# xDeepFM forward pass: embedding gather, two-layer CIN, MLP and linear terms

A Trainium2 kernel in raw Bass, and a series of changes to it. Each change is traced through the code, then its result is given.

The gpsimd engine gathers 104 blocks of embedding rows into `emb`, then splits the MLP weights, which arrive in twelve pieces through `wpiece`, into high and low parts, and at the end packs embeddings into the same buffers. The interaction network runs over 16 pairs of 512-column chunks: the tensor engine forms sums, first-layer outputs, 13 spread tiles and 13 accumulating steps of two matmuls per pair, the scalar engine applies squares and sigmoids, and the vector engine forms products and adds results into `acc1` and `acc2`. During the last pair the tensor engine transposes the packed embeddings into `stage` for the MLP. Buffers such as `x`, `xk`, `res1` and `res2` alternate by pair parity. Explicit semaphore counts, written in terms of the pair index `i`, order the engines, and three layers of tanh plus a row of weighted sums finish the output.

## The inputs

The reference program's inputs, by name, type and shape:

~~~text
r_dense: float32 [512, 13]
r_sparse: int32 [512, 26]
L0_rec_tables: float32 [26, 1250, 32]
L0_rec_lin_sparse_w: float32 [26, 1250]
L0_rec_lin_dense_w: float32 [13]
L0_rec_conv1_w: float32 [128, 676]
L0_rec_conv1_b: float32 [128]
L0_rec_conv2_w: float32 [128, 1664]
L0_rec_conv2_b: float32 [128]
L0_rec_cin_w: float32 [128, 1]
L0_rec_cin_b: float32 [1]
L0_rec_W1: float32 [845, 1024]
L0_rec_b1: float32 [1024]
L0_rec_W2: float32 [1024, 512]
L0_rec_b2: float32 [512]
L0_rec_W3: float32 [512, 256]
L0_rec_b3: float32 [256]
L0_rec_deep_w: float32 [256, 1]
L0_rec_deep_b: float32 [1]
L0_rec_bias: float32 [1]
~~~

## The kernel

This version passes the check below.

~~~python
from contextlib import ExitStack
import concourse.bass as bass
from concourse import mybir
F32 = mybir.dt.float32
F32R = mybir.dt.float32r
BF16 = mybir.dt.bfloat16
I32 = mybir.dt.int32
U32 = mybir.dt.uint32
ALU = mybir.AluOpType
ACT = mybir.ActivationFunctionType
AX = mybir.AxisListType
P = 128
B, M, V, E, ND = 512, 26, 1250, 32, 13
BT = B // P
ROW = E + 1
HALF = 64
CH = 512
NPAIR = B * E // (2 * CH)
GP = NPAIR // BT
DP = E // GP
NPR = M * (M + 1) // 2
UT = 3
UK = NPR // UT
T2 = M * HALF // P
XR = 3 * M
D1, D2, D3 = 1024, 512, 256
K1 = 7
K1_LAST = M * E + ND - (K1 - 1) * P
EMB_LAST = M * E - (K1 - 1) * P
K2, K3 = D1 // P, D2 // P
WP = 1024
C_B1, C_B2, C_B3, C_DEEP, C_CB1, C_CB2, C_CIN1, C_CIN2, C_AUX, C_END = 0, 8, 12, 14, 16, 17, 18, 19, 20, 21
def build(nc, idx, idx_base, table, dense_t, w1a, w1b, w1_fix, w2, mlp1, mlp2, mlp3, small, sel1, sel2,
          ident, ident_bf, out):
    with ExitStack() as ctx:
        def sb(name, shape, dt=F32):
            return ctx.enter_context(nc.sbuf_tensor(name, shape, dt))
        def ps(name, shape, dt=F32):
            return ctx.enter_context(nc.psum_tensor(name, shape, dt))
        def sem(name):
            return ctx.enter_context(nc.semaphore(name))
        small_sb = sb("small_sb", [P, C_END])
        sel1_sb = sb("sel1_sb", [XR, UT, UK], BF16)
        sel2_sb = sb("sel2_sb", [XR, T2, P], BF16)
        ident_sb = sb("ident_sb", [P, P])
        identb_sb = sb("identb_sb", [P, P], BF16)
        w1_hi = sb("w1_hi", [UK, UT, P], F32R)
        w1_lo = sb("w1_lo", [UK, UT, P], F32R)
        w2_sb = sb("w2_sb", [P, T2, HALF])
        m1_hi = sb("m1_hi", [P, K1, D1], F32R)
        m1_lo = sb("m1_lo", [P, K1, D1], F32R)
        m2_hi = sb("m2_hi", [P, K2, D2], F32R)
        m2_lo = sb("m2_lo", [P, K2, D2], F32R)
        m3_hi = sb("m3_hi", [P, K3, D3], F32R)
        m3_lo = sb("m3_lo", [P, K3, D3], F32R)
        rows = sb("rows", [P, BT, M], U32)
        emb = sb("emb", [P, BT, M, ROW])
        res1 = [sb(f"res1_{k}", [P, CH]) for k in range(2)]
        res2 = [sb(f"res2_{k}", [P, CH]) for k in range(2)]
        with ExitStack() as sums_of_d:
            acc1 = sums_of_d.enter_context(nc.sbuf_tensor("acc1", [P, BT, CH], F32))
            acc2 = sums_of_d.enter_context(nc.sbuf_tensor("acc2", [P, BT + 1, CH], F32))
        h1_lo = sb("h1_lo", [P, 2 * BT + 1, CH], F32R)[:, 0:K2, :]
        aux = sb("aux", [P, B])
        lin = sb("lin", [P, BT])
        with ExitStack() as early:
            idx_sb = early.enter_context(nc.sbuf_tensor("idx_sb", [P, BT, M], I32))
            base_sb = early.enter_context(nc.sbuf_tensor("base_sb", [P, BT, M], I32))
            wrap = early.enter_context(nc.sbuf_tensor("wrap", [P, BT, M], F32))
            inside = early.enter_context(nc.sbuf_tensor("inside", [P, BT, M], F32))
            clamped = early.enter_context(nc.sbuf_tensor("clamped", [P, BT, M], F32))
            w1a_sb = early.enter_context(nc.sbuf_tensor("w1a_sb", [UK, UT, P], F32))
            w1b_sb = early.enter_context(nc.sbuf_tensor("w1b_sb", [UK, UT, P], F32))
            fix_sb = early.enter_context(nc.sbuf_tensor("fix_sb", [UK, UT, M], F32))
        prod = [sb(f"prod{k}", [P, 2, CH]) for k in range(2)]
        with ExitStack() as cin:
            rest = cin.enter_context(nc.sbuf_tensor("rest", [P, M, E], F32))
            parts = cin.enter_context(nc.sbuf_tensor("parts", [P, E, 3, M], BF16))
            sq = cin.enter_context(nc.sbuf_tensor("sq", [UK, UT, CH], F32))
            sq_hi = cin.enter_context(nc.sbuf_tensor("sq_hi", [UK, UT, CH], F32R))
            sq_lo = cin.enter_context(nc.sbuf_tensor("sq_lo", [UK, UT, CH], F32R))
            x = [cin.enter_context(nc.sbuf_tensor(f"x{k}", [XR, 2 * CH], BF16)) for k in range(2)]
            xk = [cin.enter_context(nc.sbuf_tensor(f"xk{k}", [P, 2, CH], F32)) for k in range(2)]
            wpiece = [cin.enter_context(nc.sbuf_tensor(f"wpiece{k}", [P, WP], F32)) for k in range(2)]
        xt_hi = sb("xt_hi", [P, K1, B], F32R)
        xt_lo = sb("xt_lo", [P, K1, B], F32R)
        h1_hi = sb("h1_hi", [P, K2, B], F32R)
        packed = [w[:, 0:B].rearrange("p (t n) -> p t n", t=BT) for w in wpiece]
        h2_hi, h2_lo = xt_hi, xt_lo
        hf = [prod[0][:, k, :] for k in range(2)]
        h3 = prod[1]
        fold1 = res1[0][:, :].rearrange("p (t b) -> p t b", t=BT)
        fold2 = res1[1][:, :].rearrange("p (t b) -> p t b", t=BT)
        row_sb = res2[0][0:1, :]
        spread = [ps(f"spread{k}", [P, 2, CH]) for k in range(2)]
        l2out = [ps(f"l2out{k}", [P, CH]) for k in range(2)]
        l1out = ps("l1out", [P, CH])
        stage = ps("stage", [P, CH])
        stage_bf = stage[:, :].bitcast(BF16)
        row_ps = l2out[0]
        idx_in, base_in, small_in = sem("idx_in"), sem("base_in"), sem("small_in")
        w1_in, w2_in, sel_in, ident_in, dense_in = (sem("w1_in"), sem("w2_in"), sem("sel_in"),
                                                    sem("ident_in"), sem("dense_in"))
        piece_in = [sem("piece_in0"), sem("piece_in1")]
        piece_hi, piece_lo = sem("piece_hi"), sem("piece_lo")
        idx_step = sem("idx_step")
        emb_in = sem("emb_in")
        zeroed = sem("zeroed")
        w1_step = sem("w1_step")
        fix_done = sem("fix_done")
        split_step = sem("split_step")
        turned = sem("turned")
        x_ready = sem("x_ready")
        sums_done = sem("sums_done")
        hi_done = sem("hi_done")
        lo_done = sem("lo_done")
        l1_done = sem("l1_done")
        l1_read = sem("l1_read")
        xk_ready = sem("xk_ready")
        spread_done = sem("spread_done")
        prod_done = sem("prod_done")
        main_done = sem("main_done")
        res2_ready = sem("res2_ready")
        add1_done, add2_done = sem("add1_done"), sem("add2_done")
        pack_done = sem("pack_done")
        xt_done, xt_hi_done, xt_lo_done = sem("xt_done"), sem("xt_hi_done"), sem("xt_lo_done")
        dense_split = sem("dense_split")
        mlp_done = sem("mlp_done")
        tanh_done, h_hi_done, h_lo_done = sem("tanh_done"), sem("h_hi_done"), sem("h_lo_done")
        fold_step = sem("fold_step")
        row_done, row_read, out_done = sem("row_done"), sem("row_read"), sem("out_done")
        NTILE = NPAIR * T2
        PIECES = K1 + K2 // 2 + 1
        ROWS_IN = 16 * M
        MLP_BANKS = [l1out, stage]
        MT = [D1 // P, D2 // P, D3 // P]
        HT = sum(MT)
        def slot(g, t):
            return g * T2 + t
        block = ctx.enter_context(nc.Block())
        @block.sync
        def _(sp):
            sp.dma_start(idx_sb[:, :, :], idx.rearrange("(t p) m -> p t m", p=P)).then_inc(idx_in, 16)
            sp.dma_start(base_sb[:, :, :], idx_base).then_inc(base_in, 16)
            sp.dma_start(w1a_sb[:, :, :], w1a).then_inc(w1_in, 16)
            sp.dma_start(w1b_sb[:, :, :], w1b).then_inc(w1_in, 16)
            sp.dma_start(fix_sb[:, :, :], w1_fix).then_inc(w1_in, 16)
            sp.dma_start(identb_sb[:, :], ident_bf).then_inc(ident_in, 16)
            sp.dma_start(ident_sb[:, :], ident).then_inc(ident_in, 16)
            sp.dma_start(sel1_sb[:, :, :], sel1).then_inc(sel_in, 16)
            sp.dma_start(sel2_sb[:, :, :], sel2).then_inc(sel_in, 16)
            sp.dma_start(small_sb[:, :], small).then_inc(small_in, 16)
            sp.dma_start(w2_sb[:, :, :], w2).then_inc(w2_in, 16)
            sp.wait_ge(zeroed, 1)
            sp.dma_start(aux[EMB_LAST:EMB_LAST + ND, :], dense_t).then_inc(dense_in, 16)
            for k in range(PIECES):
                if k >= 2:
                    sp.wait_ge(piece_lo, k - 1)
                if k < K1:
                    n = P if k < K1 - 1 else K1_LAST
                    dst, src = wpiece[k % 2][0:n, :], mlp1[k * P:k * P + n, :]
                elif k < PIECES - 1:
                    j = 2 * (k - K1)
                    dst = wpiece[k % 2][:, :].rearrange("p (k n) -> p k n", k=2)
                    src = mlp2[j * P:(j + 2) * P, :].rearrange("(k p) n -> p k n", p=P)
                else:
                    dst = wpiece[k % 2][:, :].rearrange("p (k n) -> p k n", k=K3)
                    src = mlp3.rearrange("(k p) n -> p k n", p=P)
                sp.dma_start(dst, src).then_inc(piece_in[k % 2], 16)
            sp.wait_ge(row_read, 1)
            sp.dma_start(out.rearrange("(a b) -> a b", a=1), row_sb).then_inc(out_done, 16)
            sp.wait_ge(out_done, 16)
        @block.gpsimd
        def _(pool):
            pool.wait_ge(idx_step, 5)
            for b in range(BT):
                for m in range(M):
                    pool.indirect_dma_start(
                        out=emb[:, b, m, :], out_offset=None, in_=table,
                        in_offset=bass.IndirectOffsetOnAxis(ap=rows[:, b, m:m + 1], axis=0),
                    ).then_inc(emb_in, 16)
                pool.wait_ge(emb_in, ROWS_IN * (b + 1))
            for k in range(PIECES):
                n = K1_LAST if k == K1 - 1 else P
                if k < K1:
                    hi, lo = m1_hi[0:n, k, :], m1_lo[0:n, k, :]
                elif k < PIECES - 1:
                    j = 2 * (k - K1)
                    hi = m2_hi[:, j:j + 2, :].rearrange("p k n -> p (k n)")
                    lo = m2_lo[:, j:j + 2, :].rearrange("p k n -> p (k n)")
                else:
                    hi = m3_hi[:, :, :].rearrange("p k n -> p (k n)")
                    lo = m3_lo[:, :, :].rearrange("p k n -> p (k n)")
                pool.wait_ge(piece_in[k % 2], 16 * (k // 2 + 1))
                nc.gpsimd.tensor_copy(hi, wpiece[k % 2][0:n, :]).then_inc(piece_hi, 1)
                pool.wait_ge(piece_hi, k + 1)
                nc.gpsimd.tensor_tensor(lo, wpiece[k % 2][0:n, :], hi.bitcast(F32),
                                        ALU.subtract).then_inc(piece_lo, 1)
            pool.wait_ge(piece_lo, PIECES)
            for k in range(K1):
                n = (P if k < K1 - 1 else EMB_LAST) // E
                if k >= 2:
                    pool.wait_ge(xt_done, k - 1)
                nc.gpsimd.tensor_copy(packed[k % 2][:, :, 0:n * E].rearrange("p t (m d) -> p t m d", d=E),
                                      emb[:, :, 4 * k:4 * k + n, 0:E]).then_inc(pack_done, 1)
        @block.tensor
        def _(pe):
            def turn(g):
                for d in range(DP):
                    mm = nc.tensor.transpose(stage_bf[0:XR, d * P:(d + 1) * P],
                                             parts[:, g * DP + d, :, :].rearrange("p a m -> p (a m)"),
                                             identb_sb[:, :])
                mm.then_inc(turned, 1)
            def sums(c, u, chunk, xp):
                if c + u > 0:
                    pe.wait_ge(hi_done, UT * chunk + u)
                nc.tensor.matmul(stage[0:UK, :], sel1_sb[:, u, :], xp[:, c * CH:(c + 1) * CH],
                                 start=True, stop=True).then_inc(sums_done, 1)
            def layer1(chunk):
                pe.wait_ge(lo_done, chunk + 1)
                if not (isinstance(chunk, int) and chunk == 0):
                    pe.wait_ge(l1_read, chunk)
                k = 0
                for u in range(UT):
                    for w, s in ((w1_hi, sq_hi), (w1_lo, sq_hi), (w1_hi, sq_lo)):
                        mm = nc.tensor.matmul(l1out[:, :], w[:, u, :], s[:, u, :],
                                              start=(k == 0), stop=(k == 3 * UT - 1))
                        k += 1
                mm.then_inc(l1_done, 1)
            def spread_tile(t, k, xp):
                for c in range(2):
                    mm = nc.tensor.matmul(spread[k % 2][:, c, :], sel2_sb[:, t, :],
                                          xp[:, c * CH:(c + 1) * CH], start=True, stop=True)
                mm.then_inc(spread_done, 1)
            def main(t, k, lo):
                for c in range(2):
                    mm = nc.tensor.matmul(lo[c * HALF:(c + 1) * HALF, :], w2_sb[:, t, :],
                                          prod[k % 2][:, c, :], start=(t == 0), stop=(t == T2 - 1))
                mm.then_inc(main_done, 1)
            def turn_embeddings(k):
                if k:
                    pe.wait_ge(xt_lo_done, k)
                pe.wait_ge(pack_done, k + 1)
                n = P if k < K1 - 1 else EMB_LAST
                for b in range(BT):
                    mm = nc.tensor.transpose(stage[0:n, b * P:(b + 1) * P],
                                             packed[k % 2][:, b, 0:n], ident_sb[:, :])
                mm.then_inc(xt_done, 1)
            def pairs(b, last):
                for g in range(GP):
                    i = b * GP + g
                    end = last and g == GP - 1
                    nxt = x[(g + 1) % 2]
                    for t in range(T2):
                        k = slot(g, t)
                        pe.wait_ge(prod_done, i * T2 + t + 1)
                        main(t, k, l2out[g % 2])
                        if t + 2 < T2:
                            spread_tile(t + 2, k + 2, x[g % 2])
                        elif not end:
                            spread_tile(t + 2 - T2, k + 2, nxt)
                        if end:
                            if t % 2 == 0:
                                if t == 0:
                                    pe.wait_ge(hi_done, UT * 2 * NPAIR)
                                turn_embeddings(t // 2)
                            continue
                        if t == 0:
                            pe.wait_ge(x_ready, i + 2)
                        if t < 3:
                            sums(0, t, 2 * i + 2, nxt)
                        if t == 4:
                            layer1(2 * i + 2)
                        if 5 <= t < 8:
                            sums(1, t - 5, 2 * i + 3, nxt)
                        if t == 9:
                            layer1(2 * i + 3)
                        if t == 10 and not (last and g >= 2):
                            pe.wait_ge(split_step, 4 * (b + (1 if g < 2 else 2)))
                            pe.wait_ge(hi_done, UT * (2 * i + 4))
                            turn((g + 2) % 4)
            pe.wait_ge(w1_in, 48)
            pe.wait_ge(w1_step, 2)
            for u in range(UT):
                mm = nc.tensor.matmul(l1out[0:M, 0:P], fix_sb[:, u, :], w1a_sb[:, u, :],
                                      start=(u == 0), stop=(u == UT - 1))
            mm.then_inc(fix_done, 1)
            pe.wait_ge(ident_in, 32)
            pe.wait_ge(split_step, 4)
            turn(0)
            pe.wait_ge(x_ready, 1)
            turn(1)
            pe.wait_ge(sel_in, 32)
            pe.wait_ge(x_ready, 2)
            for c in range(2):
                for u in range(UT):
                    sums(c, u, c, x[0])
                if c == 0:
                    pe.wait_ge(w1_step, 5)
                layer1(c)
            pe.wait_ge(w2_in, 16)
            spread_tile(0, 0, x[0])
            spread_tile(1, 1, x[0])
            with pe.Fori(0, BT - 1) as b:
                pairs(b, False)
            pairs(BT - 1, True)
            pe.wait_ge(piece_lo, PIECES)
            pe.wait_ge(dense_split, 2)
            pe.wait_ge(xt_lo_done, K1)
            pe.wait_ge(l1_read, 2 * NPAIR)
            n = 0
            for layer, (hi, lo, kt, xh, xl) in enumerate((
                    (m1_hi, m1_lo, K1, xt_hi, xt_lo), (m2_hi, m2_lo, K2, h1_hi, h1_lo),
                    (m3_hi, m3_lo, K3, h2_hi, h2_lo))):
                before = sum(MT[:layer])
                for mt in range(MT[layer]):
                    if n >= 2:
                        pe.wait_ge(tanh_done, n - 1)
                    for k in range(kt):
                        if layer and mt == 0:
                            pe.wait_ge(h_lo_done, before - kt + k + 1)
                        r = K1_LAST if layer == 0 and k == K1 - 1 else P
                        for j, (w, h) in enumerate(((hi, xh), (lo, xh), (hi, xl))):
                            mm = nc.tensor.matmul(MLP_BANKS[n % 2][:, :], w[0:r, k, mt * P:(mt + 1) * P],
                                                  h[0:r, k, :], start=(k == 0 and j == 0),
                                                  stop=(k == kt - 1 and j == 2))
                    mm.then_inc(mlp_done, 1)
                    n += 1
                if layer == 0:
                    pe.wait_ge(fold_step, 6)
                    pe.wait_ge(small_in, 16)
                    pe.wait_ge(dense_in, 16)
                    pe.wait_ge(res2_ready, NPAIR + 1)
                    row = row_ps[0:1, :]
                    nc.tensor.matmul(row, small_sb[:, C_AUX:C_AUX + 1], aux[:, :], start=True, stop=False)
                    for c, f in ((C_CIN1, fold1), (C_CIN2, fold2)):
                        nc.tensor.matmul(row, small_sb[:, c:c + 1], f[:, :, :].rearrange("p t b -> p (t b)"),
                                         start=False, stop=False)
                    for t in range(BT):
                        nc.tensor.matmul(row_ps[0:1, t * P:(t + 1) * P], lin[:, t:t + 1], ident_sb[:, :],
                                         start=False, stop=False, skip_group_check=True)
            for k in range(D3 // P):
                pe.wait_ge(tanh_done, HT - D3 // P + k + 1)
                mm = nc.tensor.matmul(row_ps[0:1, :], small_sb[:, C_DEEP + k:C_DEEP + k + 1], h3[:, k, :],
                                      start=False, stop=(k == D3 // P - 1))
            mm.then_inc(row_done, 1)
        @block.scalar
        def _(act):
            def copy_x(pair, k):
                act.wait_ge(turned, pair + 1)
                nc.scalar.activation(x[k][:, :], stage_bf[0:XR, :], ACT.Copy).then_inc(x_ready, 1)
            def squares(chunk):
                if not (isinstance(chunk, int) and chunk == 0):
                    act.wait_ge(lo_done, chunk)
                    act.wait_ge(l1_done, chunk)
                for u in range(UT):
                    act.wait_ge(sums_done, chunk * UT + u + 1)
                    nc.scalar.activation(sq[:, u, :], stage[0:UK, :], ACT.Square)
                    nc.scalar.activation(sq_hi[:, u, :], stage[0:UK, :], ACT.Square).then_inc(hi_done, 1)
            def sigmoids(c, chunk, k):
                act.wait_ge(l1_done, chunk + 1)
                for q in range(2):
                    nc.scalar.activation(xk[k][q * HALF:(q + 1) * HALF, c, :], l1out[0:HALF, :], ACT.Sigmoid,
                                         bias=small_sb[0:HALF, C_CB1:C_CB1 + 1]).then_inc(xk_ready, 1)
                nc.scalar.activation(res1[k][c * HALF:(c + 1) * HALF, :], l1out[HALF:P, :], ACT.Sigmoid,
                                     bias=small_sb[HALF:P, C_CB1:C_CB1 + 1]).then_inc(l1_read, 1)
            def pairs(b, last):
                for g in range(GP):
                    i = b * GP + g
                    end = last and g == GP - 1
                    if not end:
                        for c in range(2):
                            squares(2 * i + 2 + c)
                            if c == 0:
                                act.wait_ge(prod_done, i * T2 + 1)
                            sigmoids(c, 2 * i + 2 + c, (g + 1) % 2)
                        if not (last and g >= 2):
                            copy_x(i + 2, g % 2)
                    else:
                        for k in range(K1):
                            n = P if k < K1 - 1 else EMB_LAST
                            if k == 0:
                                act.wait_ge(dense_in, 16)
                                nc.scalar.activation(xt_hi[EMB_LAST:EMB_LAST + ND, K1 - 1, :],
                                                     aux[EMB_LAST:EMB_LAST + ND, :],
                                                     ACT.Copy).then_inc(dense_split, 1)
                            act.wait_ge(xt_done, k + 1)
                            nc.scalar.activation(xt_hi[0:n, k, :], stage[0:n, :], ACT.Copy)\
                              .then_inc(xt_hi_done, 1)
                    act.wait_ge(main_done, (i + 1) * T2)
                    nc.scalar.activation(res2[g % 2][:, :], l2out[g % 2][:, :], ACT.Sigmoid,
                                         bias=small_sb[:, C_CB2:C_CB2 + 1]).then_inc(res2_ready, 1)
            for k in range(2):
                copy_x(k, k)
            act.wait_ge(small_in, 16)
            for c in range(2):
                squares(c)
                sigmoids(c, c, 0)
            with act.Fori(0, BT - 1) as b:
                pairs(b, False)
            pairs(BT - 1, True)
            n = 0
            for layer, bias in enumerate((C_B1, C_B2, C_B3)):
                for mt in range(MT[layer]):
                    act.wait_ge(mlp_done, n + 1)
                    if layer < 2 and n >= 2:
                        act.wait_ge(h_lo_done, n - 1)
                    dst = hf[n % 2] if layer < 2 else h3[:, mt, :]
                    nc.scalar.activation(dst, MLP_BANKS[n % 2][:, :], ACT.Tanh,
                                         bias=small_sb[:, bias + mt:bias + mt + 1]).then_inc(tanh_done, 1)
                    n += 1
        @block.vector
        def _(dve):
            def split(b, step):
                e = emb[:, bass.ds(b, 1), :, 0:E].rearrange("p t m d -> p (t m) d") if not isinstance(b, int) \
                    else emb[:, b, :, 0:E]
                part = [parts[:, :, j, :].rearrange("p d m -> p m d") for j in range(3)]
                if step == 0:
                    ins = nc.vector.tensor_copy(part[0], e)
                elif step == 1:
                    ins = nc.vector.tensor_tensor(rest[:, :, :], e, part[0], ALU.subtract)
                elif step == 2:
                    ins = nc.vector.tensor_copy(part[1], rest[:, :, :])
                else:
                    ins = nc.vector.tensor_tensor(part[2], rest[:, :, :], part[1], ALU.subtract)
                ins.then_inc(split_step, 1)
            def low(chunk):
                if not (isinstance(chunk, int) and chunk == 0):
                    dve.wait_ge(l1_done, chunk)
                dve.wait_ge(hi_done, UT * (chunk + 1))
                nc.vector.tensor_tensor(sq_lo[:, :, :].rearrange("p u n -> p (u n)"),
                                        sq[:, :, :].rearrange("p u n -> p (u n)"),
                                        sq_hi[:, :, :].rearrange("p u n -> p (u n)").bitcast(F32),
                                        ALU.subtract).then_inc(lo_done, 1)
            def block_of(a, b, off):
                if isinstance(b, int):
                    return a[:, b + off, :]
                return a[:, bass.ds(b + off, 1), :].rearrange("p t n -> p (t n)")
            def pairs(b, last):
                for g in range(GP):
                    i = b * GP + g
                    end = last and g == GP - 1
                    for t in range(T2):
                        k = slot(g, t)
                        dve.wait_ge(spread_done, i * T2 + t + 1)
                        if t == 0:
                            dve.wait_ge(xk_ready, 4 * (i + 1))
                        nc.vector.tensor_tensor(prod[k % 2][:, :, :].rearrange("p c n -> p (c n)"),
                                                spread[k % 2][:, :, :].rearrange("p c n -> p (c n)"),
                                                xk[g % 2][:, :, :].rearrange("p c n -> p (c n)"),
                                                ALU.mult).then_inc(prod_done, 1)
                        if t == 3 and not end:
                            low(2 * i + 2)
                        if t == 8 and not end:
                            low(2 * i + 3)
                        if t == 10:
                            dve.wait_ge(l1_read, 2 * (i + 1))
                            a = block_of(acc1, b, 0)
                            nc.vector.tensor_tensor(a, a, res1[g % 2][:, :], ALU.add).then_inc(add1_done, 1)
                        if t == 5:
                            dve.wait_ge(res2_ready, i + 1)
                            a = block_of(acc2, b, 0 if g == 0 else 1)
                            nc.vector.tensor_tensor(a, a, res2[(g + 1) % 2][:, :], ALU.add)\
                              .then_inc(add2_done, 1)
                        if g == 2 and not last and t in (0, 2, 4, 6):
                            if t == 0:
                                dve.wait_ge(emb_in, ROWS_IN * (b + 2))
                                dve.wait_ge(turned, 4 * (b + 1))
                            else:
                                dve.wait_ge(split_step, 4 * (b + 1) + t // 2)
                            split(b + 1, t // 2)
                        if end and t % 2 == 0:
                            tile = t // 2
                            n = P if tile < K1 - 1 else EMB_LAST
                            dve.wait_ge(xt_hi_done, tile + 1)
                            nc.vector.tensor_tensor(xt_lo[0:n, tile, :], stage[0:n, :],
                                                    xt_hi[0:n, tile, :].bitcast(F32), ALU.subtract)\
                              .then_inc(xt_lo_done, 1)
            dve.wait_ge(idx_in, 16)
            nc.vector.tensor_scalar(wrap[:, :, :], idx_sb[:, :, :], 0.0, float(V), ALU.is_lt, ALU.mult)\
              .then_inc(idx_step, 1)
            dve.wait_ge(idx_step, 1)
            nc.vector.tensor_tensor(inside[:, :, :], idx_sb[:, :, :], wrap[:, :, :], ALU.add).then_inc(idx_step, 1)
            dve.wait_ge(idx_step, 2)
            nc.vector.tensor_scalar(clamped[:, :, :], inside[:, :, :], 0.0, float(V - 1), ALU.max, ALU.min)\
              .then_inc(idx_step, 1)
            dve.wait_ge(base_in, 16)
            dve.wait_ge(idx_step, 3)
            nc.vector.tensor_tensor(rows[:, :, :], clamped[:, :, :], base_sb[:, :, :], ALU.add).then_inc(idx_step, 2)
            nc.vector.memset(aux[:, :], 1.0).then_inc(zeroed, 1)
            nc.vector.memset(acc1[:, :, :], 0.0).then_inc(zeroed, 1)
            nc.vector.memset(acc2[:, :, :], 0.0).then_inc(zeroed, 1)
            nc.vector.memset(res2[1][:, :], 0.0).then_inc(res2_ready, 1)
            dve.wait_ge(w1_in, 48)
            nc.vector.tensor_tensor(w1b_sb[:, :, :], w1a_sb[:, :, :], w1b_sb[:, :, :], ALU.add).then_inc(w1_step, 1)
            dve.wait_ge(w1_step, 1)
            nc.vector.tensor_scalar(w1a_sb[:, :, :], w1b_sb[:, :, :], 0.5, None, ALU.mult).then_inc(w1_step, 1)
            dve.wait_ge(fix_done, 1)
            nc.vector.tensor_copy(w1a_sb[0:M, 0, :], l1out[0:M, 0:P]).then_inc(w1_step, 1)
            dve.wait_ge(w1_step, 3)
            nc.vector.tensor_copy(w1_hi[:, :, :], w1a_sb[:, :, :]).then_inc(w1_step, 1)
            dve.wait_ge(w1_step, 4)
            nc.vector.tensor_tensor(w1_lo[:, :, :], w1a_sb[:, :, :], w1_hi[:, :, :].bitcast(F32),
                                    ALU.subtract).then_inc(w1_step, 1)
            dve.wait_ge(zeroed, 3)
            dve.wait_ge(emb_in, ROWS_IN)
            for step in range(4):
                if step:
                    dve.wait_ge(split_step, step)
                split(0, step)
            for c in range(2):
                low(c)
            with dve.Fori(0, BT - 1) as b:
                pairs(b, False)
            pairs(BT - 1, True)
            dve.wait_ge(dense_split, 1)
            nc.vector.tensor_tensor(xt_lo[EMB_LAST:EMB_LAST + ND, K1 - 1, :], aux[EMB_LAST:EMB_LAST + ND, :],
                                    xt_hi[EMB_LAST:EMB_LAST + ND, K1 - 1, :].bitcast(F32), ALU.subtract)\
              .then_inc(dense_split, 1)
            nc.vector.tensor_reduce(lin[:, :], emb[:, :, :, E], AX.X, ALU.add).then_inc(fold_step, 1)
            dve.wait_ge(res2_ready, NPAIR + 1)
            nc.vector.tensor_tensor(acc2[:, BT, :], acc2[:, BT, :], res2[1][:, :], ALU.add).then_inc(fold_step, 1)
            dve.wait_ge(add1_done, NPAIR)
            dve.wait_ge(fold_step, 2)
            for a, f, n in ((acc1[:, :, :], fold1, 3), (acc2[:, 1:BT + 1, :], fold2, 5)):
                half = a[:, :, 0:2 * P]
                nc.vector.tensor_tensor(half, half, a[:, :, 2 * P:4 * P], ALU.add).then_inc(fold_step, 1)
                dve.wait_ge(fold_step, n)
                nc.vector.tensor_tensor(f[:, :, :], a[:, :, 0:P], a[:, :, P:2 * P], ALU.add)\
                  .then_inc(fold_step, 1)
            n = 0
            for layer, (hi, lo) in enumerate(((h1_hi, h1_lo), (h2_hi, h2_lo))):
                for mt in range(MT[layer]):
                    dve.wait_ge(tanh_done, n + 1)
                    if layer and mt == 0:
                        dve.wait_ge(mlp_done, MT[0])
                    nc.vector.tensor_copy(hi[:, mt, :], hf[n % 2]).then_inc(h_hi_done, 1)
                    dve.wait_ge(h_hi_done, n + 1)
                    nc.vector.tensor_tensor(lo[:, mt, :], hf[n % 2], hi[:, mt, :].bitcast(F32),
                                            ALU.subtract).then_inc(h_lo_done, 1)
                    n += 1
            dve.wait_ge(row_done, 1)
            nc.vector.tensor_copy(row_sb, row_ps[0:1, :]).then_inc(row_read, 1)
def kernel(r_dense, r_sparse, L0_rec_tables, L0_rec_lin_sparse_w, L0_rec_lin_dense_w, L0_rec_conv1_w,
           L0_rec_conv1_b, L0_rec_conv2_w, L0_rec_conv2_b, L0_rec_cin_w, L0_rec_cin_b, L0_rec_W1, L0_rec_b1,
           L0_rec_W2, L0_rec_b2, L0_rec_W3, L0_rec_b3, L0_rec_deep_w, L0_rec_deep_b, L0_rec_bias):
    import ml_dtypes
    import numpy as np
    import concourse.bacc as bacc
    from concourse.bass_utils import run_bass_kernel_spmd
    a = np.asarray
    f32, bf = np.float32, ml_dtypes.bfloat16
    first = np.array([m for m in range(M)] + [m for m in range(M) for n in range(m + 1, M)])
    second = np.array([m for m in range(M)] + [n for m in range(M) for n in range(m + 1, M)])
    tiles = lambda w: np.ascontiguousarray(w.reshape(UT, UK, -1).transpose(1, 0, 2))
    conv1 = a(L0_rec_conv1_w).reshape(P, M, M)
    conv2 = a(L0_rec_conv2_w)[HALF:].reshape(HALF, HALF, T2, 2)
    pair_of = np.arange(NPR)
    sel1 = np.zeros((3, M, NPR), bf)
    sel1[:, first, pair_of] = 1
    sel1[:, second, pair_of] = 1
    sel2 = np.zeros((3, M, T2, 2, HALF), bf)
    fix = np.zeros((NPR, M), f32)
    fix[pair_of, first] = -1
    fix[pair_of, second] = -1
    fix[np.arange(M), np.arange(M)] = 1
    for t in range(T2):
        for j in range(2):
            sel2[:, 2 * t + j, t, j, :] = 1
    small = np.zeros((P, C_END), f32)
    small[:, C_B1:C_B2] = a(L0_rec_b1).reshape(-1, P).T
    small[:, C_B2:C_B3] = a(L0_rec_b2).reshape(-1, P).T
    small[:, C_B3:C_DEEP] = a(L0_rec_b3).reshape(-1, P).T
    small[:, C_DEEP:C_CB1] = a(L0_rec_deep_w).reshape(-1, P).T
    small[:, C_CB1] = a(L0_rec_conv1_b)
    for j in range(2):
        small[j * HALF:(j + 1) * HALF, C_CB2] = a(L0_rec_conv2_b)[HALF:]
        small[j * HALF:(j + 1) * HALF, C_CIN1] = a(L0_rec_cin_w)[:HALF, 0]
        small[j * HALF:(j + 1) * HALF, C_CIN2] = a(L0_rec_cin_w)[HALF:, 0]
    small[0, C_AUX], small[1, C_AUX], small[2, C_AUX] = a(L0_rec_cin_b)[0], a(L0_rec_deep_b)[0], a(L0_rec_bias)[0]
    small[EMB_LAST:EMB_LAST + ND, C_AUX] = a(L0_rec_lin_dense_w)
    arrays = {
        "idx": a(r_sparse),
        "idx_base": np.ascontiguousarray(np.broadcast_to(np.arange(M, dtype=np.int32) * V, (P, BT, M))),
        "table": np.concatenate([a(L0_rec_tables), a(L0_rec_lin_sparse_w)[:, :, None]], axis=2).reshape(M * V, ROW),
        "dense_t": np.ascontiguousarray(a(r_dense).T),
        "w1a": tiles(conv1[:, first, second].T),
        "w1b": tiles(conv1[:, second, first].T),
        "w1_fix": tiles(fix),
        "w2": np.ascontiguousarray(conv2.transpose(3, 1, 2, 0).reshape(P, T2, HALF)),
        "mlp1": a(L0_rec_W1), "mlp2": a(L0_rec_W2), "mlp3": a(L0_rec_W3),
        "small": small,
        "sel1": np.ascontiguousarray(sel1.reshape(XR, UT, UK)),
        "sel2": np.ascontiguousarray(sel2.reshape(XR, T2, P)),
        "ident": np.eye(P, dtype=f32),
        "ident_bf": np.eye(P, dtype=f32).astype(bf),
    }
    nc = bacc.Bacc("TRN2", target_bir_lowering=False, num_devices=1)
    args = {k: nc.dram_tensor(f"in_{k}", v.shape, mybir.dt.from_np(v.dtype), kind="ExternalInput").ap()
            for k, v in arrays.items()}
    out = nc.dram_tensor("out_row", (B,), F32, kind="ExternalOutput").ap()
    build(nc, out=out, **args)
    r = run_bass_kernel_spmd(nc, [{f"in_{k}": v for k, v in arrays.items()}], core_ids=[0])
    return r.results[0]["out_row"]
~~~

## The check

Each version is built for the chip and then run in the instruction-level simulator with its race detector on. The run must end, and the outputs must be finite and agree with the reference within bounds. A version can fail by a data race (a PSUM bank conflict among them), a semaphore race, a deadlock, NaN or inf, wrong values, a read of memory that it has not written, or a refusal by the build. The simulator fills memory that was never written with NaN and refuses most reads of bytes that still belong to an earlier tile.

## Change 1, to the kernel above

~~~diff
--- before.py
+++ after.py
@@ -372,7 +372,8 @@
                         for c in range(2):
                             squares(2 * i + 2 + c)
                             if c == 0:
-                                act.wait_ge(prod_done, i * T2 + 1)
+                                act.wait_ge(prod_done, i * T2)
+                                act.wait_ge(add1_done, i)
                             sigmoids(c, 2 * i + 2 + c, (g + 1) % 2)
                         if not (last and g >= 2):
                             copy_x(i + 2, g % 2)
~~~

The change replaces the scalar engine's wait for the first product of pair `i` with two waits, `prod_done` at `i * T2` and `add1_done` at `i`, before `sigmoids` runs. Two things are to be checked: whether every read of `xk[(g + 1) % 2]` is over before `sigmoids` rewrites it, and whether the `acc1` addition that reads `res1[(g + 1) % 2]` is over before that buffer is rewritten.

For pair `i`, `sigmoids(c, 2 * i + 2 + c, (g + 1) % 2)` fills `xk` for pair `i + 1`. `GP` is 4, so `g` and `i` share parity and this buffer last served pair `i - 1`. Its readers are that pair's 13 products, each adding one to `prod_done`. A count of `i * T2` covers every product of pairs 0 to `i - 1`. The one further product that the old count demanded reads `xk[g % 2]`, the other buffer. The reads are over.

`res1[(g + 1) % 2]` has one reader per pair, the `acc1` addition at `t == 10`, which ends in `.then_inc(add1_done, 1)`. A count of `i` means that the addition of pair `i - 1` has finished with the buffer. At `i = 0` both waits ask for zero, and `xk[1]` and `res1[1]` have not been used yet.

The wait can be met: the addition of pair `i - 1` needs `l1_read` at `2 * i`, and the scalar engine issues those sigmoids before its body for pair `i - 1` begins. Both rewrites are ordered.

Verdict: it passes the check.

Result: the version passed the check.

## Change 2, on top of change 1

~~~diff
--- before.py
+++ after.py
@@ -85,7 +85,6 @@
         xt_hi = sb("xt_hi", [P, K1, B], F32R)
         xt_lo = sb("xt_lo", [P, K1, B], F32R)
         h1_hi = sb("h1_hi", [P, K2, B], F32R)
-        packed = [w[:, 0:B].rearrange("p (t n) -> p t n", t=BT) for w in wpiece]
         h2_hi, h2_lo = xt_hi, xt_lo
         hf = [prod[0][:, k, :] for k in range(2)]
         h3 = prod[1]
@@ -122,7 +121,6 @@
         main_done = sem("main_done")
         res2_ready = sem("res2_ready")
         add1_done, add2_done = sem("add1_done"), sem("add2_done")
-        pack_done = sem("pack_done")
         xt_done, xt_hi_done, xt_lo_done = sem("xt_done"), sem("xt_hi_done"), sem("xt_lo_done")
         dense_split = sem("dense_split")
         mlp_done = sem("mlp_done")
@@ -196,13 +194,6 @@
                 pool.wait_ge(piece_hi, k + 1)
                 nc.gpsimd.tensor_tensor(lo, wpiece[k % 2][0:n, :], hi.bitcast(F32),
                                         ALU.subtract).then_inc(piece_lo, 1)
-            pool.wait_ge(piece_lo, PIECES)
-            for k in range(K1):
-                n = (P if k < K1 - 1 else EMB_LAST) // E
-                if k >= 2:
-                    pool.wait_ge(xt_done, k - 1)
-                nc.gpsimd.tensor_copy(packed[k % 2][:, :, 0:n * E].rearrange("p t (m d) -> p t m d", d=E),
-                                      emb[:, :, 4 * k:4 * k + n, 0:E]).then_inc(pack_done, 1)
         @block.tensor
         def _(pe):
             def turn(g):
@@ -238,13 +229,12 @@
                                           prod[k % 2][:, c, :], start=(t == 0), stop=(t == T2 - 1))
                 mm.then_inc(main_done, 1)
             def turn_embeddings(k):
-                if k:
-                    pe.wait_ge(xt_lo_done, k)
-                pe.wait_ge(pack_done, k + 1)
+                pe.wait_ge(xt_lo_done, k)
                 n = P if k < K1 - 1 else EMB_LAST
                 for b in range(BT):
                     mm = nc.tensor.transpose(stage[0:n, b * P:(b + 1) * P],
-                                             packed[k % 2][:, b, 0:n], ident_sb[:, :])
+                                             emb[:, b, 4 * k:4 * k + n // E, 0:E],
+                                             ident_sb[:, :])
                 mm.then_inc(xt_done, 1)
             def pairs(b, last):
                 for g in range(GP):
@@ -263,6 +253,7 @@
                             if t % 2 == 0:
                                 if t == 0:
                                     pe.wait_ge(hi_done, UT * 2 * NPAIR)
+                                    pe.wait_ge(emb_in, ROWS_IN * BT)
                                 turn_embeddings(t // 2)
                             continue
                         if t == 0:
@@ -330,7 +321,7 @@
                     pe.wait_ge(fold_step, 6)
                     pe.wait_ge(small_in, 16)
                     pe.wait_ge(dense_in, 16)
-                    pe.wait_ge(res2_ready, NPAIR + 1)
+                    pe.wait_ge(res2_ready, NPAIR)
                     row = row_ps[0:1, :]
                     nc.tensor.matmul(row, small_sb[:, C_AUX:C_AUX + 1], aux[:, :], start=True, stop=False)
                     for c, f in ((C_CIN1, fold1), (C_CIN2, fold2)):
@@ -389,6 +380,7 @@
                             nc.scalar.activation(xt_hi[0:n, k, :], stage[0:n, :], ACT.Copy)\
                               .then_inc(xt_hi_done, 1)
                     act.wait_ge(main_done, (i + 1) * T2)
+                    act.wait_ge(add2_done, i)
                     nc.scalar.activation(res2[g % 2][:, :], l2out[g % 2][:, :], ACT.Sigmoid,
                                          bias=small_sb[:, C_CB2:C_CB2 + 1]).then_inc(res2_ready, 1)
             for k in range(2):
@@ -459,7 +451,7 @@
                             a = block_of(acc1, b, 0)
                             nc.vector.tensor_tensor(a, a, res1[g % 2][:, :], ALU.add).then_inc(add1_done, 1)
                         if t == 5:
-                            dve.wait_ge(res2_ready, i + 1)
+                            dve.wait_ge(res2_ready, i)
                             a = block_of(acc2, b, 0 if g == 0 else 1)
                             nc.vector.tensor_tensor(a, a, res2[(g + 1) % 2][:, :], ALU.add)\
                               .then_inc(add2_done, 1)
@@ -491,7 +483,7 @@
             nc.vector.memset(aux[:, :], 1.0).then_inc(zeroed, 1)
             nc.vector.memset(acc1[:, :, :], 0.0).then_inc(zeroed, 1)
             nc.vector.memset(acc2[:, :, :], 0.0).then_inc(zeroed, 1)
-            nc.vector.memset(res2[1][:, :], 0.0).then_inc(res2_ready, 1)
+            nc.vector.memset(res2[1][:, :], 0.0).then_inc(zeroed, 1)
             dve.wait_ge(w1_in, 48)
             nc.vector.tensor_tensor(w1b_sb[:, :, :], w1a_sb[:, :, :], w1b_sb[:, :, :], ALU.add).then_inc(w1_step, 1)
             dve.wait_ge(w1_step, 1)
@@ -503,7 +495,7 @@
             dve.wait_ge(w1_step, 4)
             nc.vector.tensor_tensor(w1_lo[:, :, :], w1a_sb[:, :, :], w1_hi[:, :, :].bitcast(F32),
                                     ALU.subtract).then_inc(w1_step, 1)
-            dve.wait_ge(zeroed, 3)
+            dve.wait_ge(zeroed, 4)
             dve.wait_ge(emb_in, ROWS_IN)
             for step in range(4):
                 if step:
@@ -519,7 +511,7 @@
                                     xt_hi[EMB_LAST:EMB_LAST + ND, K1 - 1, :].bitcast(F32), ALU.subtract)\
               .then_inc(dense_split, 1)
             nc.vector.tensor_reduce(lin[:, :], emb[:, :, :, E], AX.X, ALU.add).then_inc(fold_step, 1)
-            dve.wait_ge(res2_ready, NPAIR + 1)
+            dve.wait_ge(res2_ready, NPAIR)
             nc.vector.tensor_tensor(acc2[:, BT, :], acc2[:, BT, :], res2[1][:, :], ALU.add).then_inc(fold_step, 1)
             dve.wait_ge(add1_done, NPAIR)
             dve.wait_ge(fold_step, 2)
~~~

The change removes `packed`, transposes slices of `emb` directly, counts the `res2[1]` memset on `zeroed`, and guards `res2` with `add2_done`. Two things are to be checked: whether `nc.tensor.transpose` accepts the strided `emb` slice and yields the columns `packed` held, and whether the shifted `res2_ready` counts and the `add2_done` wait order every write and read of `res2`.

`emb` has shape `[P, BT, M, ROW]` with `ROW` = 33, since each row carries 32 embedding values and one linear weight. The slice `emb[:, b, 4 * k:4 * k + n // E, 0:E]` therefore has, behind the partitions, 4 fields (2 at `k = 6`) at a step of 33 and 32 elements at a step of 1. They would merge into one run of 128 only at a field step of 32. `packed` held the same columns densely, and `parts` merges through `"p a m -> p (a m)"`.

The Trainium skill's TensorE page describes a transpose as a matmul, `out = in.T @ identity`, so the data is the stationary operand. That operand must be a [K, M] pattern: partitions and one free dimension. This slice has two, so the build refuses the first transpose in `turn_embeddings`, reached from `pairs(BT - 1, True)`.

The `res2` counts are consistent: pair `i` adds after `res2_ready` reaches `i`, which covers pairs 0 to `i - 1`, and rewrites wait for `add2_done` at `i`. They never run, because no kernel is built.

Verdict: the build refuses it.

Result: the version was refused by the build.

~~~text
AssertionError: matmul: the stationary operand (lhsT) lowers to [[3432, 128], [33, 4], [1, 32]], which must be a [K, M] pattern with exactly one free dimension (got 3 dims including the partition dim); slice or rearrange lhsT so its free dims merge (the compiler back end: "RHS AP can only have one free dimension")
  line 197, in build: @block.tensor
  line 297, in _: pairs(BT - 1, True)
  line 257, in pairs: turn_embeddings(t // 2)
  line 235, in turn_embeddings: mm = nc.tensor.transpose(stage[0:n, b * P:(b + 1) * P],
~~~

## Change 3, on top of change 1

~~~diff
--- before.py
+++ after.py
@@ -196,7 +196,6 @@
                 pool.wait_ge(piece_hi, k + 1)
                 nc.gpsimd.tensor_tensor(lo, wpiece[k % 2][0:n, :], hi.bitcast(F32),
                                         ALU.subtract).then_inc(piece_lo, 1)
-            pool.wait_ge(piece_lo, PIECES)
             for k in range(K1):
                 n = (P if k < K1 - 1 else EMB_LAST) // E
                 if k >= 2:
@@ -330,7 +329,7 @@
                     pe.wait_ge(fold_step, 6)
                     pe.wait_ge(small_in, 16)
                     pe.wait_ge(dense_in, 16)
-                    pe.wait_ge(res2_ready, NPAIR + 1)
+                    pe.wait_ge(res2_ready, NPAIR)
                     row = row_ps[0:1, :]
                     nc.tensor.matmul(row, small_sb[:, C_AUX:C_AUX + 1], aux[:, :], start=True, stop=False)
                     for c, f in ((C_CIN1, fold1), (C_CIN2, fold2)):
@@ -389,6 +388,7 @@
                             nc.scalar.activation(xt_hi[0:n, k, :], stage[0:n, :], ACT.Copy)\
                               .then_inc(xt_hi_done, 1)
                     act.wait_ge(main_done, (i + 1) * T2)
+                    act.wait_ge(add2_done, i)
                     nc.scalar.activation(res2[g % 2][:, :], l2out[g % 2][:, :], ACT.Sigmoid,
                                          bias=small_sb[:, C_CB2:C_CB2 + 1]).then_inc(res2_ready, 1)
             for k in range(2):
@@ -459,7 +459,7 @@
                             a = block_of(acc1, b, 0)
                             nc.vector.tensor_tensor(a, a, res1[g % 2][:, :], ALU.add).then_inc(add1_done, 1)
                         if t == 5:
-                            dve.wait_ge(res2_ready, i + 1)
+                            dve.wait_ge(res2_ready, i)
                             a = block_of(acc2, b, 0 if g == 0 else 1)
                             nc.vector.tensor_tensor(a, a, res2[(g + 1) % 2][:, :], ALU.add)\
                               .then_inc(add2_done, 1)
@@ -491,7 +491,7 @@
             nc.vector.memset(aux[:, :], 1.0).then_inc(zeroed, 1)
             nc.vector.memset(acc1[:, :, :], 0.0).then_inc(zeroed, 1)
             nc.vector.memset(acc2[:, :, :], 0.0).then_inc(zeroed, 1)
-            nc.vector.memset(res2[1][:, :], 0.0).then_inc(res2_ready, 1)
+            nc.vector.memset(res2[1][:, :], 0.0).then_inc(zeroed, 1)
             dve.wait_ge(w1_in, 48)
             nc.vector.tensor_tensor(w1b_sb[:, :, :], w1a_sb[:, :, :], w1b_sb[:, :, :], ALU.add).then_inc(w1_step, 1)
             dve.wait_ge(w1_step, 1)
@@ -503,7 +503,7 @@
             dve.wait_ge(w1_step, 4)
             nc.vector.tensor_tensor(w1_lo[:, :, :], w1a_sb[:, :, :], w1_hi[:, :, :].bitcast(F32),
                                     ALU.subtract).then_inc(w1_step, 1)
-            dve.wait_ge(zeroed, 3)
+            dve.wait_ge(zeroed, 4)
             dve.wait_ge(emb_in, ROWS_IN)
             for step in range(4):
                 if step:
@@ -519,7 +519,7 @@
                                     xt_hi[EMB_LAST:EMB_LAST + ND, K1 - 1, :].bitcast(F32), ALU.subtract)\
               .then_inc(dense_split, 1)
             nc.vector.tensor_reduce(lin[:, :], emb[:, :, :, E], AX.X, ALU.add).then_inc(fold_step, 1)
-            dve.wait_ge(res2_ready, NPAIR + 1)
+            dve.wait_ge(res2_ready, NPAIR)
             nc.vector.tensor_tensor(acc2[:, BT, :], acc2[:, BT, :], res2[1][:, :], ALU.add).then_inc(fold_step, 1)
             dve.wait_ge(add1_done, NPAIR)
             dve.wait_ge(fold_step, 2)
~~~

The change drops the gpsimd wait on `piece_lo` before packing, moves the `res2[1]` memset's count to `zeroed`, and adds an `add2_done` wait before `res2` is written. Two things are to be checked: whether the last subtractions have finished reading `wpiece` before the copies into `packed` overwrite it, and whether the shifted `res2_ready` counts still make each `acc2` addition read a finished `res2`.

`PIECES` is 7 + 4 + 1 = 12, so the last piece is 11 and lies in `wpiece[1]`. Its subtraction reads all 1024 columns and raises `piece_lo` to 12. The packing loop follows directly. Its copy for `k = 0` writes `wpiece[0]`, whose last reader, the subtraction of piece 10, stands before the copy of piece 11 that `pool.wait_ge(piece_hi, k + 1)` saw complete.

The copy for `k = 1` writes `packed[1]`, the first 512 columns of `wpiece[1]`. The `if k >= 2:` guard gives it no wait, and the newest completion gpsimd has waited for is `piece_hi` at 12, which precedes the last subtraction. The write is unordered against that read: a data race. By the Trainium skill's GPSIMD page each core keeps to its own partitions and starts an instruction after its share of the previous one, so a chip would not be harmed; the checker's rule is broken.

The `res2` counts hold: pair `i` adds after `res2_ready` reaches `i`, and its rewrite follows `add2_done` at `i`.

Verdict: it fails with a data race.

Result: the version failed with a data race.

~~~text
RaceCondition: Single-core race (core 0)
WRITE(wpiece1) without proper synchronization with prior op READ(wpiece1) which is Pool instruction #133, but this WRITE is only synchronized with Pool instructions through #132.
Prior Instruction I-456 :  PL TensorTensor wait:S[piece_hi]>=12 out=[dt.float32r@m3_lo_set:[[1024, 128], [1, 1024]]] in=[dt.float32@wpiece1_set:[[1024, 128], [1, 1024]], dt.float32@m3_hi_set:[[1024, 128], [1, 1024]]] op=AluOpType.subtract  update:S[piece_lo]++1
Current Instruction I-458 :  PL TensorCopy out=[dt.float32@wpiece1_set:[[1024, 128], [1, 512]]] in=[dt.float32@emb_set+132:[[3432, 128], [858, 4], [33, 4], [1, 32]]]  update:S[pack_done]++1
~~~

## Change 4, on top of change 1

~~~diff
--- before.py
+++ after.py
@@ -263,6 +263,7 @@
                             if t % 2 == 0:
                                 if t == 0:
                                     pe.wait_ge(hi_done, UT * 2 * NPAIR)
+                                    pe.wait_ge(emb_in, ROWS_IN * BT)
                                 turn_embeddings(t // 2)
                             continue
                         if t == 0:
@@ -330,7 +331,7 @@
                     pe.wait_ge(fold_step, 6)
                     pe.wait_ge(small_in, 16)
                     pe.wait_ge(dense_in, 16)
-                    pe.wait_ge(res2_ready, NPAIR + 1)
+                    pe.wait_ge(res2_ready, NPAIR)
                     row = row_ps[0:1, :]
                     nc.tensor.matmul(row, small_sb[:, C_AUX:C_AUX + 1], aux[:, :], start=True, stop=False)
                     for c, f in ((C_CIN1, fold1), (C_CIN2, fold2)):
@@ -389,6 +390,7 @@
                             nc.scalar.activation(xt_hi[0:n, k, :], stage[0:n, :], ACT.Copy)\
                               .then_inc(xt_hi_done, 1)
                     act.wait_ge(main_done, (i + 1) * T2)
+                    act.wait_ge(add2_done, i)
                     nc.scalar.activation(res2[g % 2][:, :], l2out[g % 2][:, :], ACT.Sigmoid,
                                          bias=small_sb[:, C_CB2:C_CB2 + 1]).then_inc(res2_ready, 1)
             for k in range(2):
@@ -459,7 +461,7 @@
                             a = block_of(acc1, b, 0)
                             nc.vector.tensor_tensor(a, a, res1[g % 2][:, :], ALU.add).then_inc(add1_done, 1)
                         if t == 5:
-                            dve.wait_ge(res2_ready, i + 1)
+                            dve.wait_ge(res2_ready, i)
                             a = block_of(acc2, b, 0 if g == 0 else 1)
                             nc.vector.tensor_tensor(a, a, res2[(g + 1) % 2][:, :], ALU.add)\
                               .then_inc(add2_done, 1)
@@ -491,7 +493,7 @@
             nc.vector.memset(aux[:, :], 1.0).then_inc(zeroed, 1)
             nc.vector.memset(acc1[:, :, :], 0.0).then_inc(zeroed, 1)
             nc.vector.memset(acc2[:, :, :], 0.0).then_inc(zeroed, 1)
-            nc.vector.memset(res2[1][:, :], 0.0).then_inc(res2_ready, 1)
+            nc.vector.memset(res2[1][:, :], 0.0).then_inc(zeroed, 1)
             dve.wait_ge(w1_in, 48)
             nc.vector.tensor_tensor(w1b_sb[:, :, :], w1a_sb[:, :, :], w1b_sb[:, :, :], ALU.add).then_inc(w1_step, 1)
             dve.wait_ge(w1_step, 1)
@@ -503,7 +505,7 @@
             dve.wait_ge(w1_step, 4)
             nc.vector.tensor_tensor(w1_lo[:, :, :], w1a_sb[:, :, :], w1_hi[:, :, :].bitcast(F32),
                                     ALU.subtract).then_inc(w1_step, 1)
-            dve.wait_ge(zeroed, 3)
+            dve.wait_ge(zeroed, 4)
             dve.wait_ge(emb_in, ROWS_IN)
             for step in range(4):
                 if step:
@@ -519,7 +521,7 @@
                                     xt_hi[EMB_LAST:EMB_LAST + ND, K1 - 1, :].bitcast(F32), ALU.subtract)\
               .then_inc(dense_split, 1)
             nc.vector.tensor_reduce(lin[:, :], emb[:, :, :, E], AX.X, ALU.add).then_inc(fold_step, 1)
-            dve.wait_ge(res2_ready, NPAIR + 1)
+            dve.wait_ge(res2_ready, NPAIR)
             nc.vector.tensor_tensor(acc2[:, BT, :], acc2[:, BT, :], res2[1][:, :], ALU.add).then_inc(fold_step, 1)
             dve.wait_ge(add1_done, NPAIR)
             dve.wait_ge(fold_step, 2)
~~~

The change counts the `res2[1]` memset on `zeroed`, shifts the `res2_ready` waits by one, and adds waits on `add2_done` and, before `turn_embeddings`, on `emb_in`. Two things are to be checked: whether each `acc2` addition reads a `res2` buffer that is complete and not yet rewritten, and whether the new waits on `add2_done` and `emb_in` can always be met.

The scalar engine adds one to `res2_ready` per pair, now with no memset in the count. At `t == 5` of pair `i` the vector engine waits for `i`, so pairs 0 to `i - 1` are written, and reads `res2[(g + 1) % 2]`, the result of pair `i - 1`. Pair 0 reads the zeros in `res2[1]`, counted as the fourth increment of `zeroed` and waited for by `dve.wait_ge(zeroed, 4)`. The next writer of the buffer read in pair `i` is pair `i + 1`, which waits for `add2_done` at `i + 1`, the addition of pair `i`. The closing addition, and the tensor engine before it reuses `l2out[0]` as `row_ps`, wait for all 16 results.

`add2_done` at `i` needs the addition of pair `i - 1`, which needs `res2_ready` at `i - 1`, a result of pair `i - 2`. The chain only runs backwards and ends at zero. For `emb_in`, `ROWS_IN * BT` is 416 × 4 = 1664, and the `BT * M` = 104 gathers add 16 each, 1664 in all; gpsimd issues them after `idx_step` reaches 5, before any packing. Both waits are met.

Verdict: it passes the check.

Result: the version passed the check.

## Change 5, on top of change 4

~~~diff
--- before.py
+++ after.py
@@ -244,7 +244,8 @@
                 n = P if k < K1 - 1 else EMB_LAST
                 for b in range(BT):
                     mm = nc.tensor.transpose(stage[0:n, b * P:(b + 1) * P],
-                                             packed[k % 2][:, b, 0:n], ident_sb[:, :])
+                                             emb[:, b, 4 * k:4 * k + n // E, 0:E],
+                                             ident_sb[:, :])
                 mm.then_inc(xt_done, 1)
             def pairs(b, last):
                 for g in range(GP):
@@ -263,7 +264,6 @@
                             if t % 2 == 0:
                                 if t == 0:
                                     pe.wait_ge(hi_done, UT * 2 * NPAIR)
-                                    pe.wait_ge(emb_in, ROWS_IN * BT)
                                 turn_embeddings(t // 2)
                             continue
                         if t == 0:
~~~

The change makes `turn_embeddings` transpose slices of `emb` instead of `packed`, and removes the tensor engine's wait on `emb_in`, while gpsimd still fills `packed` and counts `pack_done`. Two things are to be checked: whether the wait on `pack_done` places all gathers into `emb` before the transposes, and whether `nc.tensor.transpose` accepts the strided `emb` slice and reads the intended columns.

The 104 gathers add 16 each to `emb_in`, and gpsimd itself waits for `ROWS_IN * (b + 1)`, up to 1664, before it touches the weight pieces. The packing copies come after those waits, so the first increment of `pack_done` already follows every gather. `pe.wait_ge(pack_done, k + 1)` therefore puts all of `emb` before the transposes, and the removed wait on `emb_in` adds nothing.

The new operand is `emb[:, b, 4 * k:4 * k + n // E, 0:E]`. A row of `emb` is `ROW` = 33 elements, so at `k = 0`, where `n` is 128, the slice is 4 fields at a step of 33 times 32 elements at a step of 1. The linear weight sits between consecutive fields, so the two dimensions do not merge. The old operand, `packed[k % 2][:, b, 0:n]`, was one dense run of 128.

A transpose computes `in.T @ identity`, which makes the data the stationary operand, and that operand must have exactly one free dimension. The slice names the right columns with two, so the build stops at this call.

Verdict: the build refuses it.

Result: the version was refused by the build.

~~~text
AssertionError: matmul: the stationary operand (lhsT) lowers to [[3432, 128], [33, 4], [1, 32]], which must be a [K, M] pattern with exactly one free dimension (got 3 dims including the partition dim); slice or rearrange lhsT so its free dims merge (the compiler back end: "RHS AP can only have one free dimension")
  line 206, in build: @block.tensor
  line 307, in _: pairs(BT - 1, True)
  line 267, in pairs: turn_embeddings(t // 2)
  line 246, in turn_embeddings: mm = nc.tensor.transpose(stage[0:n, b * P:(b + 1) * P],
~~~

## Change 6, on top of change 4

~~~diff
--- before.py
+++ after.py
@@ -238,9 +238,7 @@
                                           prod[k % 2][:, c, :], start=(t == 0), stop=(t == T2 - 1))
                 mm.then_inc(main_done, 1)
             def turn_embeddings(k):
-                if k:
-                    pe.wait_ge(xt_lo_done, k)
-                pe.wait_ge(pack_done, k + 1)
+                pe.wait_ge(xt_lo_done, k)
                 n = P if k < K1 - 1 else EMB_LAST
                 for b in range(BT):
                     mm = nc.tensor.transpose(stage[0:n, b * P:(b + 1) * P],
@@ -263,7 +261,6 @@
                             if t % 2 == 0:
                                 if t == 0:
                                     pe.wait_ge(hi_done, UT * 2 * NPAIR)
-                                    pe.wait_ge(emb_in, ROWS_IN * BT)
                                 turn_embeddings(t // 2)
                             continue
                         if t == 0:
~~~

The change removes the tensor engine's waits on `pack_done` and `emb_in`, makes its `xt_lo_done` wait unconditional, and leaves `turn_embeddings` reading `packed`. Two things are to be checked: whether each gpsimd copy into `packed[k % 2]` is complete before the transposes read it, and whether `stage` has been fully read by the scalar and vector engines before each group of transposes overwrites it.

`packed[0]` is the first 512 columns of `wpiece[0]`. The sync engine's DMAs for pieces 0, 2, 4, 6, 8 and 10 write that buffer, and gpsimd packs into it only after `pool.wait_ge(piece_lo, PIECES)`, behind all twelve pieces. In the last pair the tensor engine waits for `prod_done`, for `hi_done` at 96, and then for `xt_lo_done` at `k`, which is zero for the first call. These counts come from the vector and scalar engines' work on products and squares. They carry neither `piece_in[0]` nor `pack_done`.

The first transpose thus reads `wpiece[0]` with the weight DMAs into it unordered: a data race, and on a chip it can transpose MLP weights. The packing copy is unordered against this read too, but it lies behind the pieces, so the DMA is the earlier conflict.

`stage` is safe: `hi_done` at 96 follows the last squares read from it, and `xt_lo_done` at `k` follows the vector engine's read of the previous tile, itself after `xt_hi_done`, the scalar engine's read.

Verdict: it fails with a data race.

Result: the version failed with a data race.

~~~text
RaceCondition: Single-core race (core 0)
READ(wpiece0) without proper synchronization with prior op WRITE(wpiece0) that updates piece_in0 to 48, but this READ only waited on piece_in0 >= 0. The prior op is SDMA packets on HWDGE queue of SP (qSPDynamicHW) engines 0,1,2,3,4,5,6,7,8,9,10,11,12,13,14,15 (#16 on engine 0).
Prior Instruction I-72 :  SP DMACopy wait:S[piece_lo]>=3 out=[dt.float32@wpiece0_set:[[1024, 128], [1, 1024]]] in=[dt.float32@in_mlp1_set+524288:[[1024, 128], [1, 1024]]] queue=qSPDynamicHW mode=Copy oob_is_err=True cce_op=AluOpType.bypass single_packet=False ant_dge_precooked=True  update:S[piece_in0]+=16
[cut]
~~~
